# A change to a kernel

A Trainium2 kernel in raw Bass. Each change is traced through the code before it is run; then its result is given, and at the end why.

## The inputs

The reference program's inputs, by name, type and shape:

~~~text
x: float32 [128, 64, 128]
ctx_1024: float32 [128, 64, 128]
L0_attn_Wq: float32 [128, 128]
L0_attn_Wk: float32 [128, 128]
L0_attn_Wv: float32 [128, 128]
L0_attn_Wo: float32 [128, 128]
L0_attn_omega: float32 [128, 64]
L0_attn_W1: float32 [128, 512]
L0_attn_b1: float32 [512]
L0_attn_W2: float32 [512, 128]
L0_attn_b2: float32 [128]
L0_attn_gamma: float32 [128]
L0_attn_beta: float32 [128]
L0_xattn_Wq: float32 [128, 128]
L0_xattn_Wk: float32 [128, 128]
L0_xattn_Wv: float32 [128, 128]
L0_ffn_wf: float32 [128, 128]
L0_ffn_uf: float32 [128, 128]
L0_ffn_bf: float32 [128]
L0_ffn_wi: float32 [128, 128]
L0_ffn_ui: float32 [128, 128]
L0_ffn_bi: float32 [128]
L0_ffn_wc: float32 [128, 128]
L0_ffn_uc: float32 [128, 128]
L0_ffn_bc: float32 [128]
L0_ffn_wo: float32 [128, 128]
L0_ffn_uo: float32 [128, 128]
L0_ffn_bo: float32 [128]
L0_ffn_in_c: float32 [128]
~~~

## The kernel

This version passes the check below. Parts that the changes do not touch are left out, as marked.

~~~python
from contextlib import ExitStack
import numpy as np
import concourse.bass as bass
from concourse import mybir
F32 = mybir.dt.float32
F32R = mybir.dt.float32r
BF16 = mybir.dt.bfloat16
ALU = mybir.AluOpType
ACT = mybir.ActivationFunctionType
AX = mybir.AxisListType
P = 128
SEQS, SEQ, D = 128, 64, 128
TOKENS = SEQS * SEQ
T = 2
BT = T * P
NB = TOKENS // BT
STEPS = BT // SEQ
HEADS, DH, M = 2, 64, 128
FC = 4
VW = D + 1
GT = 4
NG = TOKENS // (GT * P)
FEAT_EPS = 1e-6
LN_EPS = 1e-5
ATTN_LN_EPS = 1e6
GAMMA, THETA, SCALE_BASE = 0.96875, 10000.0, 512.0
W_COLS = [("aq_T", D), ("ak_T", D), ("av_T", D), ("ao", D), ("omega_T", M), ("aq", D), ("ak", D),
          ("w1", FC * P), ("w2", FC * P), ("b1", FC), ("gamma", 1), ("beta", 1), ("b2", D),
          ("rq", D), ("rk", D), ("rv", D), ("wf", D), ("wi", D), ("wc", D),
          ("uf", D), ("ui", D), ("uc", D), ("wo", D), ("uo", D), ("c0", 1)]
C_COLS = [("ident", P), ("causal", P), ("decay", P), ("q_cos", SEQ), ("q_sin", SEQ),
          ("k_cos", SEQ), ("k_sin", SEQ), ("part", 3)]
def offsets(cols):
    at, where = 0, {}
    for name, n in cols:
        where[name] = (at, at + n)
        at += n
    return where, at
def program(nc, x_rows, x_cols, ctx_cols, weights, bias_rows, consts, out):
    wat, wn = offsets(W_COLS)
    cat, cn = offsets(C_COLS)
    LAST = NB + 3
    LOOP0 = 4
    def live(b):
        return not isinstance(b, int) or 0 <= b < NB
    def nth(b, per, k):
        return b * per + k
    with ExitStack() as ctx:
        def sb(name, shape, dt=F32):
            return ctx.enter_context(nc.sbuf_tensor(name, shape, dt))
        def sem(name):
            return ctx.enter_context(nc.semaphore(name))
        wts = sb("wts", [P, wn])
        con = sb("con", [P, cn])
        bias_in = sb("bias_in", [3, 4 * D])
        bias_rest = sb("bias_rest", [3, 4 * D])
# ... lines 57 to 64 left out
        sw_hi = sb("sw_hi", [P, split_n], F32R)
        sw_lo = sb("sw_lo", [P, split_n], F32R)
# ... lines 67 to 71 left out
        def w(name):
            return wts[:, wat[name][0]:wat[name][1]]
        def s(name, of):
            return of[:, split_at[name][0]:split_at[name][1]]
        def c(name):
            return con[:, cat[name][0]:cat[name][1]]
        ident = c("ident")
        def turned(table):
            return c(table).unsqueeze(1).broadcast_to([P, STEPS, SEQ])
# ... lines 81 to 94 left out
        feat = sb("feat", [P, T, 4 * M])
# ... lines 96 to 121 left out
        x2_hi = sb("x2_hi", [P, BT], F32R)
        x2_lo = sb("x2_lo", [P, BT], F32R)
# ... lines 124 to 130 left out
        gain = sb("gain", [P, SEQ])
        x2_all = sb("x2_all", [P, TOKENS])
        x2T_all = sb("x2T_all", [P, TOKENS])
        state2 = sb("state2", [P, 2, SEQ])
        add_row = sb("add_row", [P, D])
        add_hi = sb("add_hi", [P, D], F32R)
        add_lo = sb("add_lo", [P, D], F32R)
        ident_r = sb("ident_r", [P, P], F32R)
        e_h = sb("e_h", [P, 2, GT * D])
        e_st = sb("e_st", [P, 4, GT, 6])
        e_mv = sb("e_mv", [P, 4, GT, 2])
        e_ve = sb("e_ve", [P, 4, GT])
        e_rs = sb("e_rs", [P, 4, GT])
        GATE = ctx.enter_context(nc.psum_tensor("gate_banks", [P, 1024], F32))
        bank = [None, None] + [ctx.enter_context(nc.psum_tensor(f"bank{n}", [P, 512], F32)) for n in range(2, 5)]
        pair = ctx.enter_context(nc.psum_tensor("banks56", [P, 2, 512], F32))
        bank += [pair[:, 0, :], pair[:, 1, :], ctx.enter_context(nc.psum_tensor("bank7", [P, 512], F32))]
        Z = [bank[2], bank[4]]
        VQ = [bank[3], bank[5]]
        NORM_T, Q, HID, FEAT_T = bank[6], bank[3], [bank[6], bank[7]], [bank[2], bank[4]]
        RSC, Y, ASC, ROUT, K, V = bank[5], bank[3], bank[6], bank[7], bank[2], bank[4]
        NUM, X1_T, X2_T = [bank[5], bank[6]], bank[3], bank[7]
        OUT_Z = [bank[3], bank[4]]
        w_in, xT_in, xa_in, xb_in, ctx_in = (sem(n) for n in ("w_in", "xT_in", "xa_in", "xb_in", "ctx_in"))
        prep_mm, prep_dve, prep_pool, prep_chain = (sem(n) for n in ("prep_mm", "prep_dve", "prep_pool", "prep_chain"))
        (proj_mm, gatex_mm, step_mm, norm_T, q_mm, hid_mm, feat_T, rsc_mm, y_mm, asc_mm,
         rout_mm, k_mm, v_mm, num_mm, x1_T, x2_T) = (sem(n) for n in (
             "proj_mm", "gatex_mm", "step_mm", "norm_T", "q_mm", "hid_mm", "feat_T",
             "rsc_mm", "y_mm", "asc_mm", "rout_mm", "k_mm", "v_mm", "num_mm", "x1_T", "x2_T"))
        (xhi_a, chi_a, sq_a, val_a, exp_a, nhi_a, hid_a, featT_a, v_a, x1T_a, x1hi_a, x2T_a,
         tanh_a, k_a) = (sem(n) for n in (
             "xhi_a", "chi_a", "sq_a", "val_a", "exp_a", "nhi_a", "hid_a", "featT_a", "v_a", "x1T_a",
             "x1hi_a", "x2T_a", "tanh_a", "k_a"))
        (top_v, max_v, bias_v, parts_v, state_v, un_v, qmul_v, rw_v, s1_v, aw_v, s2_v, x1_v,
         den_v, rden_v, u0_v, u_v, x2_v, nlo_v) = (sem(n) for n in (
             "top_v", "max_v", "bias_v", "parts_v", "state_v", "un_v", "qmul_v", "rw_v",
             "s1_v", "aw_v", "s2_v", "x1_v", "den_v", "rden_v", "u0_v", "u_v", "x2_v",
             "nlo_v"))
        st_v = [sem(f"st{n}_v") for n in range(3)]
        mv_v = [sem(f"mv{n}_v") for n in range(3)]
        ve_p = [sem(f"ve{n}_p") for n in range(3)]
        rs_p = [sem(f"rs{n}_p") for n in range(3)]
        q_p, kmul_p, k_p, xb_p, keep_p, xlo_p, clo_p, x1lo_p, x2lo_p = (sem(n) for n in (
            "q_p", "kmul_p", "k_p", "xb_p", "keep_p", "xlo_p", "clo_p", "x1lo_p", "x2lo_p"))
        (f_st2, f_add_mm, f_add, f_hi, f_lo, f_z, f_tanh, f_s, f_sp, f_st, f_mv, f_ve, f_rs, f_o) = (
            sem(n) for n in ("f_st2", "f_add_mm", "f_add", "f_hi", "f_lo", "f_z", "f_tanh", "f_s", "f_sp",
                             "f_st", "f_mv", "f_ve", "f_rs", "f_o"))
        stored = [sem("f_out0"), sem("f_out1")]
        def group(of, g, t0=0, t1=GT):
            return of[:, bass.ds(g * (GT * D) + t0 * D, (t1 - t0) * D)]
        block = ctx.enter_context(nc.Block())
        @block.sync
        def _(sp):
            sp.dma_start(wts[:], weights).then_inc(w_in, 16)
            sp.dma_start(con[:], consts).then_inc(w_in, 16)
            sp.dma_start(bias_in[:], bias_rows).then_inc(w_in, 16)
            def step(j):
                if live(j):
                    b = j
                    if live(b - 1):
                        sp.wait_ge(xlo_p, nth(b - 1, 1, 1))
                    sp.dma_start(xT[:], x_cols[bass.ds(b, 1), :, :].rearrange("o p n -> (o p) n")
                                 ).then_inc(xT_in, 16)
                if live(j - 1):
                    b = j - 1
                    if live(b - 1):
                        sp.wait_ge(u_v, nth(b - 1, 1, 1))
                    sp.dma_start(x_attn[:].rearrange("p t d -> p (t d)"),
                                 x_rows[bass.ds(b, 1), :, :].rearrange("o p n -> (o p) n")
                                 ).then_inc(xa_in, 16)
                if live(j - 2):
                    b = j - 2
                    if live(b - 1):
                        sp.wait_ge(xb_p, nth(b - 1, 1, 1))
                    sp.dma_start(x_mlp[:].rearrange("p t d -> p (t d)"),
                                 x_rows[bass.ds(b, 1), :, :].rearrange("o p n -> (o p) n")
                                 ).then_inc(xb_in, 16)
                    if live(b - 1):
                        sp.wait_ge(v_mm, nth(b - 1, 1, 1))
                    sp.dma_start(ctxT[:], ctx_cols[bass.ds(b, 1), :, :].rearrange("o p n -> (o p) n")
                                 ).then_inc(ctx_in, 16)
            for j in range(LOOP0):
                step(j)
            with sp.Fori(LOOP0, NB) as j:
                step(j)
            for j in range(NB, NB + 2):
                step(j)
            def store(g, odd):
                sp.wait_ge(f_o, g + 1)
                sp.dma_start(out[bass.ds(g, 1), :, :].rearrange("o p n -> (o p) n"),
                             group(x2_all, g)).then_inc(stored[odd], 16)
            with sp.Fori(0, NG - 1, 2) as g:
                store(g, 0)
                store(g + 1, 1)
            for odd in range(2):
                sp.wait_ge(stored[odd], 16 * (NG // 2))
        @block.tensor
        def _(pe):
            pe.wait_ge(w_in, 48)
            for h in range(HEADS):
                r = slice(DH * h, DH * h + DH)
                pe.matmul(bank[2 + h][:, 0:P], w("aq_T")[r, :], w("omega_T")[r, :], start=True, stop=True)
                pe.matmul(bank[2 + h][:, P:2 * P], w("ak_T")[r, :], w("omega_T")[r, :], start=True, stop=True)
                pe.matmul(bank[2 + h][:, 2 * P:3 * P], w("av_T")[r, :], w("ao")[r, :],
                          start=True, stop=True).then_inc(prep_mm, 1)
            for f in range(FC):
                mm = pe.matmul(bank[4][:, f:f + 1], w("w1")[:, f * P:(f + 1) * P], w("beta"), start=True, stop=True)
            mm.then_inc(prep_mm, 1)
            pe.wait_ge(prep_dve, 1)
            pe.wait_ge(prep_pool, 1)
            def three(dst, lhs_lo, lhs_hi, rhs_lo, rhs_hi, start=True):
                pe.matmul(dst, lhs_lo, rhs_hi, start=start, stop=False, skip_group_check=not start)
                pe.matmul(dst, lhs_hi, rhs_lo, start=False, stop=False, skip_group_check=not start)
                return pe.matmul(dst, lhs_hi, rhs_hi, start=False, stop=True, skip_group_check=not start)
            def front(b, t):
                if t == 0:
                    pe.wait_ge(xhi_a, nth(b, 1, 1))
                    pe.wait_ge(xlo_p, nth(b, 1, 1))
                if live(b - 2) and t == 0:
                    pe.wait_ge(k_a, nth(b - 2, 1, 1))
                    pe.wait_ge(x1hi_a, nth(b - 2, 1, 1))
                if live(b - 2) and t == 1:
                    pe.wait_ge(v_a, nth(b - 2, 1, 1))
                if live(b - 1) and t == 1:
                    pe.wait_ge(u_v, nth(b - 1, 1, 1))
                r = slice(t * P, (t + 1) * P)
                w_lo, w_hi = s("front", sw_lo), s("front", sw_hi)
                three(Z[t][:], x_lo[:, r], x_hi[:, r], w_lo[:, 0:512], w_hi[:, 0:512])
                three(VQ[t][:], x_lo[:, r], x_hi[:, r], w_lo[:, 512:1024], w_hi[:, 512:1024]).then_inc(proj_mm, 1)
            def gates_x(b):
                pe.wait_ge(x2T_a, nth(b, 1, 1))
                pe.wait_ge(x2lo_p, nth(b, 1, 1))
                if live(b - 1):
                    pe.wait_ge(tanh_a, nth(b - 1, STEPS, STEPS))
                for g in range(3):
                    pe.matmul(GATE[:, g * BT:(g + 1) * BT], bias_parts[:, g * D:(g + 1) * D], ones3[:],
                              start=(g != 1), stop=False, skip_group_check=True)
                for g in range(3):
                    r = slice(g * D, (g + 1) * D)
                    three(GATE[:, g * BT:(g + 1) * BT], s("gate_w", sw_lo)[:, r], s("gate_w", sw_hi)[:, r],
                          x2_lo[:], x2_hi[:], start=False)
            def step(b, k):
                pe.wait_ge(state_v, nth(b, STEPS, k + 1))
                for g in range(3):
                    at = g * BT + k * SEQ
                    mm = pe.matmul(GATE[:, at:at + SEQ], gate_u[:, g, :], state[:],
                                   start=False, stop=True, skip_group_check=True)
                mm.then_inc(step_mm, 1)
            def turn(dst, src, done):
                for t in range(T):
                    mm = pe.transpose(dst[:, t * P:(t + 1) * P], src[:, t, :], ident)
                mm.then_inc(done, 1)
            def body(i):
                if live(i):
                    front(i, 0)
                if live(i - 3):
                    gates_x(i - 3)
                    step(i - 3, 0)
                if live(i - 1):
                    pe.wait_ge(un_v, nth(i - 1, 1, 1))
                    turn(NORM_T, u_n, norm_T)
                if live(i):
                    front(i, 1)
                if live(i - 2):
                    pe.wait_ge(x1lo_p, nth(i - 2, 1, 1))
                    if live(i):
                        pe.wait_ge(sq_a, nth(i, T, 1))
                        pe.wait_ge(val_a, nth(i, T, 1))
                    three(Q[:, 0:BT], s("rq", sw_lo), s("rq", sw_hi), x1_lo[:], x1_hi[:])
                    three(Q[:, BT:2 * BT], s("rq_rot", sw_lo), s("rq_rot", sw_hi), x1_lo[:],
                          x1_hi[:]).then_inc(q_mm, 1)
                if live(i - 1):
                    pe.wait_ge(nhi_a, nth(i - 1, 1, 1))
                    pe.wait_ge(nlo_v, nth(i - 1, 1, 1))
                    for f in range(FC):
                        r = slice(f * P, (f + 1) * P)
                        mm = three(HID[f // 2][:, (f % 2) * BT:(f % 2 + 1) * BT], s("w1", sw_lo)[:, r],
                                   s("w1", sw_hi)[:, r], n_lo[:], n_hi[:])
                        if f % 2 == 1:
                            mm.then_inc(hid_mm, 1)
                if live(i - 3):
                    step(i - 3, 1)
                if live(i):
                    for t in range(T):
                        pe.wait_ge(exp_a, nth(i, T, t + 1))
                        for j in range(4):
                            mm = pe.transpose(FEAT_T[t][:, j * P:(j + 1) * P],
                                              feat[:, t, j * M:(j + 1) * M], ident)
                        mm.then_inc(feat_T, 1)
                if live(i - 2):
                    pe.wait_ge(q_p, nth(i - 2, 1, 1))
                    pe.wait_ge(k_p, nth(i - 2, 1, 1))
                    if live(i):
                        pe.wait_ge(sq_a, nth(i, T, 2))
                        pe.wait_ge(val_a, nth(i, T, 2))
                    for t in range(T):
                        r = slice(t * P, (t + 1) * P)
                        mm = pe.matmul(RSC[:, r], kT[:, r], qT[:, r], start=True, stop=True)
                    mm.then_inc(rsc_mm, 1)
                if live(i - 1):
                    pe.wait_ge(hid_a, nth(i - 1, FC, FC))
                    for t in range(T):
                        for f in range(FC):
                            mm = pe.matmul(Y[:, t * P:(t + 1) * P], hidden[:, f, t * P:(t + 1) * P],
                                           w("w2")[:, f * P:(f + 1) * P], start=(f == 0), stop=(f == FC - 1))
                    mm.then_inc(y_mm, 1)
                if live(i):
                    pe.wait_ge(featT_a, nth(i, T, T))
                    for t in range(T):
                        for h in range(HEADS):
                            at = (t * HEADS + h) * P
                            mm = pe.matmul(ASC[:, at:at + P], featT[:, t, (HEADS + h) * P:(HEADS + h + 1) * P],
                                           featT[:, t, h * P:(h + 1) * P], start=True, stop=True)
                    mm.then_inc(asc_mm, 1)
                if live(i - 2):
                    pe.wait_ge(rw_v, nth(i - 2, 1, 1))
                    pe.wait_ge(v_a, nth(i - 2, 1, 1))
                    for t in range(T):
                        mm = pe.matmul(ROUT[:, t * P:(t + 1) * P], ret_w[:, t, :], rv[:, t, :],
                                       start=True, stop=True)
                    mm.then_inc(rout_mm, 1)
                if live(i - 3):
                    step(i - 3, 2)
                if live(i - 1):
# ... lines 355 to 359 left out
                    for t in range(T):
                        mm = pe.matmul(V[:, t * P:(t + 1) * P], ctxT[:, t * P:(t + 1) * P], w("rv"),
                                       start=True, stop=True)
                    mm.then_inc(v_mm, 1)
                if live(i):
                    pe.wait_ge(aw_v, nth(i, 1, 1))
                    pe.wait_ge(val_a, nth(i, T, T))
                    for t in range(T):
                        for h in range(HEADS):
                            mm = pe.matmul(NUM[t][:, h * VW:(h + 1) * VW], attn_w[:, t, h * P:(h + 1) * P],
                                           values[:, t, h, :], start=True, stop=True)
                        mm.then_inc(num_mm, 1)
                if live(i - 1):
                    pe.wait_ge(x1_v, nth(i - 1, 1, 1))
                    turn(X1_T, x1, x1_T)
                if live(i - 3):
                    step(i - 3, 3)
                if live(i - 2):
                    pe.wait_ge(x2_v, nth(i - 2, 1, 1))
                    turn(X2_T, x2, x2_T)
            for i in range(LOOP0):
                body(i)
            with pe.Fori(LOOP0, NB - 1, 2) as i:
                body(i)
                body(i + 1)
            for i in range(NB, LAST):
                body(i)
            pe.wait_ge(f_st2, 2)
            pe.matmul(bank[2][:, 0:D], ones3[:, 0:P], bias_parts[:, 3 * D:4 * D], start=True, stop=False)
            pe.matmul(bank[2][:, 0:D], state2[:].rearrange("p a b -> p (a b)"), out_u[:],
                      start=False, stop=True).then_inc(f_add_mm, 1)
            pe.wait_ge(f_hi, 1)
            pe.wait_ge(f_lo, 1)
            def output(g, odd):
                if g >= 2:
                    pe.wait_ge(f_tanh, g - 1)
                for part in (add_lo, add_hi):
                    pe.matmul(OUT_Z[odd][:].rearrange("p (t d) -> p t d", t=GT), ident_r[:],
                              part[:].unsqueeze(1).broadcast_to([P, GT, D]),
                              start=(part is add_lo), stop=False, skip_group_check=True)
                for t in range(GT):
                    mm = pe.matmul(OUT_Z[odd][:, t * D:(t + 1) * D], x2T_all[:, (g * GT + t) * P:(g * GT + t + 1) * P], w("wo"),
                                   start=False, stop=True, skip_group_check=True)
                mm.then_inc(f_z, 1)
            for g in range(NG):
                output(g, g % 2)
        @block.scalar
        def _(act):
            act.wait_ge(w_in, 48)
            act.wait_ge(prep_dve, 1)
            def squares(b, t):
                act.wait_ge(proj_mm, nth(b, T, t + 1))
                act.activation(qk_sq[:, t, :], VQ[t][:, 2 * P:4 * P], ACT.Square).then_inc(sq_a, 1)
                if live(b - 1):
                    act.wait_ge(num_mm, nth(b - 1, T, t + 1))
                act.activation(values[:, t, :, 0:D], VQ[t][:, 0:2 * P].rearrange("p (h d) -> p h d", h=HEADS),
                               ACT.Copy).then_inc(val_a, 1)
            def features(b, t):
                act.wait_ge(bias_v, nth(b, T, t + 1))
                for j in range(4):
                    ins = act.activation(feat[:, t, j * M:(j + 1) * M], Z[t][:, j * P:(j + 1) * P], ACT.Exp,
                                         bias=z_bias[:, t, j:j + 1])
                ins.then_inc(exp_a, 1)
            def tanh(b, k):
                act.wait_ge(step_mm, nth(b, STEPS, k + 1))
                view = GATE[:, 0:3 * BT].rearrange("p (g n) -> p g n", g=3)
                act.activation(gates[:], view[:, :, k * SEQ:(k + 1) * SEQ], ACT.Tanh).then_inc(tanh_a, 1)
            def x_part(b):
                act.wait_ge(xT_in, nth(b, 16, 16))
                if live(b - 1):
                    act.wait_ge(proj_mm, nth(b - 1, T, T))
                act.activation(x_hi[:], xT[:], ACT.Copy).then_inc(xhi_a, 1)
            def relu(b, f):
                act.wait_ge(hid_mm, nth(b, 2, f // 2 + 1))
                act.activation(hidden[:, f, :], HID[f // 2][:, (f % 2) * BT:(f % 2 + 1) * BT], ACT.Relu,
                               bias=b1[:, f:f + 1]).then_inc(hid_a, 1)
            def body(i):
                if isinstance(i, int) and i == 0:
                    x_part(0)
                if live(i):
                    squares(i, 0)
                    features(i, 0)
                if live(i - 3):
                    tanh(i - 3, 0)
                if live(i - 1):
                    act.wait_ge(norm_T, nth(i - 1, 1, 1))
                    act.activation(n_hi[:], NORM_T[:, 0:BT], ACT.Copy).then_inc(nhi_a, 1)
                if live(i):
                    squares(i, 1)
                if live(i - 1):
                    relu(i - 1, 0)
                    relu(i - 1, 1)
                if live(i):
                    features(i, 1)
                if live(i - 1):
                    relu(i - 1, 2)
                    relu(i - 1, 3)
                if live(i - 3):
                    tanh(i - 3, 1)
                if live(i):
                    for t in range(T):
                        act.wait_ge(feat_T, nth(i, T, t + 1))
                        act.activation(featT[:, t, :], FEAT_T[t][:], ACT.Copy, bias=FEAT_EPS,
                                       scale=float(M) ** -0.5).then_inc(featT_a, 1)
                if not (isinstance(i, int) and not live(i + 1)):
                    x_part(i + 1)
                if live(i - 1):
                    act.wait_ge(ctx_in, nth(i - 1, 16, 16))
                    if live(i - 2):
                        act.wait_ge(k_mm, nth(i - 2, 1, 1))
                    act.activation(ctx_hi[:], ctxT[:], ACT.Copy).then_inc(chi_a, 1)
                if live(i - 3):
                    tanh(i - 3, 2)
                if live(i - 1):
                    act.wait_ge(k_mm, nth(i - 1, 1, 1))
                    if live(i - 2):
                        act.wait_ge(kmul_p, nth(i - 2, 1, 1))
                    act.activation(k_two[:], K[:], ACT.Copy).then_inc(k_a, 1)
                    act.wait_ge(v_mm, nth(i - 1, 1, 1))
                    act.activation(rv[:].rearrange("p t d -> p (t d)"), V[:, 0:BT], ACT.Copy).then_inc(v_a, 1)
                    act.wait_ge(x1_T, nth(i - 1, 1, 1))
                    act.activation(x1T[:], X1_T[:, 0:BT], ACT.Copy).then_inc(x1T_a, 1)
                    act.activation(x1_hi[:], X1_T[:, 0:BT], ACT.Copy).then_inc(x1hi_a, 1)
                if live(i - 3):
                    tanh(i - 3, 3)
                if live(i - 2):
                    act.wait_ge(x2_T, nth(i - 2, 1, 1))
                    act.activation(x2_hi[:], X2_T[:, 0:BT], ACT.Copy)
                    act.activation(x2T_all[:, bass.ds((i - 2) * BT, BT)], X2_T[:, 0:BT], ACT.Copy).then_inc(x2T_a, 1)
            for i in range(LOOP0):
                body(i)
            with act.Fori(LOOP0, NB - 3, 2) as i:
                body(i)
                body(i + 1)
            for i in range(NB - 2, LAST):
                body(i)
            def last(g, odd, first):
                act.wait_ge(f_z, g + 1)
                if not first:
                    act.wait_ge(f_s, g - 1)
                    act.wait_ge(f_sp, g - 1)
                act.activation(e_h[:, odd, :], OUT_Z[odd][:], ACT.Tanh).then_inc(f_tanh, 1)
            last(0, 0, True)
            last(1, 1, True)
            with act.Fori(2, NG - 1, 2) as g:
                last(g, 0, False)
                last(g + 1, 1, False)
        @block.vector
        def _(dve):
            for t in range(T):
                nc.vector.memset(values[:, t, :, D:VW], 1.0)
            dve.memset(ones3[:], 1.0)
            dve.memset(minus_half[:], -0.5)
            dve.memset(ln_eps[:, 0, :], ATTN_LN_EPS)
            dve.memset(ln_eps[:, 1, :], LN_EPS)
            dve.wait_ge(w_in, 48)
            for name in ("rq", "rk"):
                src = w(name).rearrange("p (n two) -> p n two", two=2)
                dst = s(name + "_rot", sw).rearrange("p (n two) -> p n two", two=2)
                dve.tensor_scalar(dst[:, :, 0], src[:, :, 1], -1.0, None, ALU.mult)
                dve.tensor_copy(dst[:, :, 1], src[:, :, 0])
                dve.tensor_copy(s(name, sw), w(name))
            dve.tensor_scalar(s("w1", sw), w("w1"), w("gamma"), None, ALU.mult)
            for g, name in enumerate(("wf", "wi", "wc")):
                dve.tensor_scalar(s("gate_w", sw)[:, g * D:(g + 1) * D], w(name), 0.5 if g < 2 else 1.0, None, ALU.mult)
# ... lines 525 to 534 left out
            pick = c("part")[0:3, :]
            dve.tensor_scalar(bias_sum[:], bias_piece[:, 0, :], pick[:, 0:1], None, ALU.mult).then_inc(prep_chain, 1)
            dve.wait_ge(prep_chain, 6)
            dve.scalar_tensor_tensor(bias_sum[:], bias_piece[:, 1, :], pick[:, 1:2], bias_sum[:], ALU.mult,
# ... lines 539 to 546 left out
            dve.wait_ge(prep_chain, 9)
            dve.tensor_scalar(state[:], state[:], w("c0"), None, ALU.mult).then_inc(state_v, 1)
            dve.wait_ge(prep_mm, HEADS + 1)
            fw = s("front", sw)
# ... lines 551 to 559 left out
            dve.wait_ge(prep_chain, 10)
            dve.tensor_copy(sw_hi[:], sw[:]).then_inc(prep_chain, 1)
            dve.wait_ge(prep_chain, 11)
            dve.tensor_tensor(sw_lo[:], sw[:], sw_hi[:].bitcast(F32), ALU.subtract).then_inc(prep_dve, 1)
            dve.wait_ge(prep_pool, 1)
            half_scale2 = -0.5 * float(DH) ** -0.5
            def z_tops(b, t):
                dve.wait_ge(proj_mm, nth(b, T, t + 1))
                dve.tensor_reduce(z_top[:, t, :], Z[t][:].rearrange("p (j m) -> p j m", j=4), AX.X, ALU.max)
                dve.wait_ge(sq_a, nth(b, T, t + 1))
                dve.tensor_reduce(sq_sum[:, t, :], qk_sq[:, t, :].rearrange("p (j d) -> p j d", j=4), AX.X,
                                  ALU.add).then_inc(top_v, 1)
            def z_maxima(b, t):
                dve.wait_ge(top_v, nth(b, T, t + 1))
                dve.scalar_tensor_tensor(z_max[:, t, :], sq_sum[:, t, :], half_scale2, z_top[:, t, :],
                                         ALU.mult, ALU.add).then_inc(max_v, 1)
            def z_biases(b, t):
                dve.wait_ge(max_v, nth(b, T, t + 1))
                dve.scalar_tensor_tensor(z_bias[:, t, :], sq_sum[:, t, :], half_scale2, z_max[:, t, :],
                                         ALU.mult, ALU.subtract).then_inc(bias_v, 1)
            def cell_keep(b, k):
                dve.wait_ge(tanh_a, nth(b, STEPS, k + 1))
                dve.scalar_tensor_tensor(keep[:], gates[:, 0, :], 1.0, state[:], ALU.add, ALU.mult)
            def cell_gain(b, k):
                dve.scalar_tensor_tensor(gain[:], gates[:, 1, :], 1.0, gates[:, 2, :], ALU.add,
                                         ALU.mult).then_inc(parts_v, 1)
            def cell_state(b, k):
                dve.wait_ge(parts_v, nth(b, STEPS, k + 1))
                dve.scalar_tensor_tensor(state[:], keep[:], 0.5, gain[:], ALU.mult, ALU.add).then_inc(state_v, 1)
            def row_stats(n, src, b):
                for t in range(T):
                    ins = dve.bn_stats(st[n][:, t, :], src[:, t, :])
                ins.then_inc(st_v[n], 1)
            def mean_var(n, b):
                if isinstance(b, int):
                    dve.wait_ge(st_v[n], nth(b, 1, 1))
                for t in range(T):
                    ins = dve.bn_aggr(mv[n][:, t, :], st[n][:, t, :])
                ins.then_inc(mv_v[n], 1)
            def normalise(n, dst, src, b, t, done):
                if t == 0:
                    dve.wait_ge(rs_p[n], nth(b, 1, 1))
                ins = dve.tensor_scalar(dst[:, t, :], src[:, t, :], mv[n][:, t, 0:1], rstd[n][:, t:t + 1],
                                        ALU.subtract, ALU.mult)
                if t == T - 1:
                    ins.then_inc(done, 1)
            three_dims = "p (s n) -> p s n"
            def body(i):
                if live(i):
                    z_tops(i, 0)
# ... lines 610 to 633 left out
                if live(i - 2):
                    dve.tensor_tensor(q_s[:].rearrange(three_dims, s=STEPS),
                                      Q[:, BT:2 * BT].rearrange(three_dims, s=STEPS),
                                      turned("q_sin"), ALU.mult).then_inc(qmul_v, 1)
                if live(i):
                    z_biases(i, 1)
# ... lines 640 to 643 left out
                if live(i - 2):
                    dve.wait_ge(rsc_mm, nth(i - 2, 1, 1))
                    dve.tensor_tensor(ret_w[:], RSC[:, 0:BT].rearrange("p (t n) -> p t n", t=T),
                                      c("decay").unsqueeze(1).broadcast_to([P, T, P]),
                                      ALU.mult).then_inc(rw_v, 1)
                if live(i - 1):
                    dve.wait_ge(y_mm, nth(i - 1, 1, 1))
# ... lines 651 to 655 left out
                if live(i):
                    dve.wait_ge(asc_mm, nth(i, 1, 1))
                    dve.tensor_tensor(attn_w[:].rearrange("p t (h n) -> p (t h) n", h=HEADS),
                                      ASC[:].rearrange("p (j n) -> p j n", j=T * HEADS),
                                      c("causal").unsqueeze(1).broadcast_to([P, T * HEADS, P]),
                                      ALU.mult).then_inc(aw_v, 1)
                if live(i - 2):
                    dve.wait_ge(rout_mm, nth(i - 2, 1, 1))
# ... lines 664 to 689 left out
                if live(i):
# ... lines 691 to 697 left out
                    for t in range(T):
                        dve.scalar_tensor_tensor(u[:, t, :], NUM[t][:, 0:D], rden[:, t, 0:1], x_attn[:, t, :],
                                                 ALU.mult, ALU.add).then_inc(u0_v, 1)
                    for t in range(T):
                        dve.wait_ge(u0_v, nth(i, T, t + 1))
                        ins = dve.scalar_tensor_tensor(u[:, t, :], NUM[t][:, VW:VW + D], rden[:, t, 1:2], u[:, t, :],
                                                       ALU.mult, ALU.add)
                    ins.then_inc(u_v, 1)
                    dve.wait_ge(u_v, nth(i, 1, 1))
                    row_stats(0, u, i)
                if live(i - 3):
                    cell_keep(i - 3, 3)
                    if live(i):
                        dve.wait_ge(st_v[0], nth(i, 1, 1))
                    cell_gain(i - 3, 3)
                if live(i):
                    mean_var(0, i)
                if live(i - 3):
                    cell_state(i - 3, 3)
            for i in range(LOOP0):
                body(i)
            with dve.Fori(LOOP0, NB - 1, 2) as i:
                body(i)
                body(i + 1)
            for i in range(NB, LAST):
                body(i)
            dve.wait_ge(state_v, STEPS * NB + 1)
            for n in range(2):
                dve.tensor_copy(state2[:, n, :], state[:]).then_inc(f_st2, 1)
            dve.wait_ge(f_add_mm, 1)
            dve.tensor_copy(ident_r[:], ident)
            dve.wait_ge(keep_p, NB)
            dve.tensor_copy(add_row[:], bank[2][:, 0:D]).then_inc(f_add, 1)
            dve.wait_ge(f_add, 1)
            dve.tensor_copy(add_hi[:], add_row[:]).then_inc(f_hi, 1)
            dve.wait_ge(f_hi, 1)
            dve.tensor_tensor(add_lo[:], add_row[:], add_hi[:].bitcast(F32), ALU.subtract).then_inc(f_lo, 1)
            def residual(g, odd, stats_too):
                dve.wait_ge(f_tanh, g + 1)
                if stats_too:
                    dve.wait_ge(f_st, g)
                dve.tensor_tensor(group(x2_all, g, 0, GT - 1), group(x2_all, g, 0, GT - 1),
                                  e_h[:, odd, 0:(GT - 1) * D], ALU.add).then_inc(f_s, 1)
            def moments(g, n):
                for t in range(GT):
                    ins = dve.bn_aggr(e_mv[:, n, t, :], e_st[:, n, t, :])
                ins.then_inc(f_mv, 1)
            def scaled(g, n):
                dve.wait_ge(f_rs, g + 1)
                for t in range(GT):
                    ins = dve.tensor_scalar(group(x2_all, g, t, t + 1), group(x2_all, g, t, t + 1),
                                            e_mv[:, n, t, 0:1], e_rs[:, n, t:t + 1], ALU.subtract, ALU.mult)
                ins.then_inc(f_o, 1)
            def summed(g, n):
                for t in range(GT):
                    ins = dve.bn_stats(e_st[:, n, t, :], group(x2_all, g, t, t + 1))
                ins.then_inc(f_st, 1)
            def stage(g, n):
                residual(g, n % 2, n > 0 or not isinstance(g, int) or g > 0)
                if not isinstance(g, int) or g >= 1:
                    moments(g - 1, (n - 1) % 4)
                dve.wait_ge(f_s, g + 1)
                dve.wait_ge(f_sp, g + 1)
                if not isinstance(g, int) or g >= 2:
                    scaled(g - 2, (n - 2) % 4)
                summed(g, n)
            for g in range(4):
                stage(g, g)
            with dve.Fori(4, NG - 3, 4) as g:
                for n in range(4):
                    stage(g + n, n)
            dve.wait_ge(f_st, NG)
            moments(NG - 1, 3)
            scaled(NG - 2, 2)
            scaled(NG - 1, 3)
        @block.gpsimd
        def _(pool):
            pool.wait_ge(w_in, 48)
            for g, un_ in enumerate(("uf", "ui", "uc")):
                half = 0.5 if g < 2 else 1.0
                pool.tensor_scalar(gate_u[:, g, :], w(un_), 0.5 * half, 1.0, ALU.mult, ALU.mult)
            pool.tensor_scalar(out_u[:], w("uo"), 0.5, 1.0, ALU.mult, ALU.mult).then_inc(prep_pool, 1)
            pool.wait_ge(prep_dve, 1)
            def root(n, b):
                pool.wait_ge(mv_v[n], nth(b, 1, 1))
                pool.tensor_tensor(ve[n][:], mv[n][:, :, 1], ln_eps[:, min(n, 1), 0:T], ALU.add).then_inc(ve_p[n], 1)
                pool.wait_ge(ve_p[n], nth(b, 1, 1))
                pool.tensor_tensor(rstd[n][:], ve[n][:], minus_half[:, 0:T], ALU.pow).then_inc(rs_p[n], 1)
            def x_part(b):
                pool.wait_ge(xhi_a, nth(b, 1, 1))
                pool.tensor_tensor(x_lo[:], xT[:], x_hi[:].bitcast(F32), ALU.subtract).then_inc(xlo_p, 1)
            def keys(b):
                pool.wait_ge(k_a, nth(b, 1, 1))
                three_dims = "p (s n) -> p s n"
                pool.tensor_tensor(k_c[:].rearrange(three_dims, s=STEPS), k_two[:, 0:BT].rearrange(three_dims, s=STEPS),
                                   turned("k_cos"), ALU.mult)
                pool.tensor_tensor(k_s[:].rearrange(three_dims, s=STEPS),
                                   k_two[:, BT:2 * BT].rearrange(three_dims, s=STEPS),
                                   turned("k_sin"), ALU.mult).then_inc(kmul_p, 1)
                pool.wait_ge(kmul_p, nth(b, 1, 1))
                pool.tensor_tensor(kT[:], k_c[:], k_s[:], ALU.add).then_inc(k_p, 1)
            def body(i):
                if isinstance(i, int) and i == 0:
                    x_part(0)
                if live(i - 2):
                    keys(i - 2)
                if live(i - 1):
                    b = i - 1
                    pool.wait_ge(xb_in, nth(b, 16, 16))
                    if live(b - 1):
                        pool.wait_ge(s1_v, nth(b - 1, 1, 1))
                    pool.tensor_tensor(x_mlp_b[:], x_mlp[:], w("b2").unsqueeze(1).broadcast_to([P, T, D]),
                                       ALU.add).then_inc(xb_p, 1)
                if live(i - 2):
                    pool.wait_ge(qmul_v, nth(i - 2, 1, 1))
                    pool.tensor_tensor(qT[:], q_c[:], q_s[:], ALU.add).then_inc(q_p, 1)
                if not (isinstance(i, int) and not live(i + 1)):
                    x_part(i + 1)
                if live(i - 1):
                    pool.wait_ge(chi_a, nth(i - 1, 1, 1))
                    pool.tensor_tensor(ctx_lo[:], ctxT[:], ctx_hi[:].bitcast(F32), ALU.subtract).then_inc(clo_p, 1)
                    root(1, i - 1)
                if live(i - 2):
                    root(2, i - 2)
                if live(i - 1):
                    pool.wait_ge(x1hi_a, nth(i - 1, 1, 1))
                    pool.tensor_tensor(x1_lo[:], x1T[:], x1_hi[:].bitcast(F32), ALU.subtract).then_inc(x1lo_p, 1)
                if live(i - 2):
                    pool.wait_ge(x2T_a, nth(i - 2, 1, 1))
                    pool.tensor_tensor(x2_lo[:], x2T_all[:, bass.ds((i - 2) * BT, BT)], x2_hi[:].bitcast(F32),
                                       ALU.subtract).then_inc(x2lo_p, 1)
                if live(i):
                    root(0, i)
                if live(i - 2):
                    pool.wait_ge(x2_v, nth(i - 2, 1, 1))
                    pool.tensor_copy(x2_all[:, bass.ds((i - 2) * BT, BT)],
                                     x2[:].rearrange("p t d -> p (t d)")).then_inc(keep_p, 1)
            for i in range(LOOP0):
                body(i)
            with pool.Fori(LOOP0, NB - 3, 2) as i:
                body(i)
                body(i + 1)
            for i in range(NB - 2, LAST):
                body(i)
            def residual(g, odd):
                pool.wait_ge(f_tanh, g + 1)
                pool.tensor_tensor(group(x2_all, g, GT - 1, GT), group(x2_all, g, GT - 1, GT),
                                   e_h[:, odd, (GT - 1) * D:GT * D], ALU.add).then_inc(f_sp, 1)
            def rooted(g, n):
                pool.wait_ge(f_mv, g + 1)
                pool.tensor_tensor(e_ve[:, n, :], e_mv[:, n, :, 1], ln_eps[:, 1, :], ALU.add).then_inc(f_ve, 1)
                pool.wait_ge(f_ve, g + 1)
                pool.tensor_tensor(e_rs[:, n, :], e_ve[:, n, :], minus_half[:], ALU.pow).then_inc(f_rs, 1)
            pool.wait_ge(keep_p, NB)
            residual(0, 0)
            for g in range(1, 5):
                residual(g, g % 2)
                rooted(g - 1, g - 1)
            with pool.Fori(5, NG - 3, 4) as g:
                for n in range(4):
                    residual(g + n, (n + 1) % 2)
# ... lines 859 to 868 left out
    scale = vec[None, :] ** (pos / f(SCALE_BASE))[:, None]
# ... lines 870 to 878 left out
    part = np.zeros((P, 3), f)
# ... lines 880 to 883 left out
def kernel(**inputs):
# ... lines 885 to 890 left out
    pack = {
# ... lines 892 to 895 left out
        "beta": a["L0_attn_beta"][:, None], "b2": np.tile(a["L0_attn_b2"][None, :], (P, 1)),
# ... lines 897 to 903 left out
    arrays = {
        "x_rows": blocks(a["x"]), "x_cols": columns(a["x"]), "ctx_cols": columns(a["ctx_1024"]),
        "weights": np.concatenate([pack[n] for n, _ in W_COLS], axis=1),
        "bias_rows": np.tile(rows[None, :], (3, 1)),
# ... lines 908 to 911 left out
    args = [nc.dram_tensor(k, v.shape, F32, kind="ExternalInput").ap() for k, v in arrays.items()]
    out = nc.dram_tensor("out", (NG, P, GT * D), F32, kind="ExternalOutput").ap()
# ... lines 914 to 918 left out
~~~

## The check

Each version is built for the chip and then run in the instruction-level simulator with its race detector on. The run must end, and the outputs must be finite and agree with the reference within bounds. A version can fail by a data race, a semaphore race, a deadlock, NaN or inf, wrong values, a read of memory that it has not written, or a refusal by the build. The simulator fills memory that was never written with NaN and refuses most reads of bytes that still belong to an earlier tile.

## Change 1, to the kernel above

~~~diff
--- before.py
+++ after.py
@@ -19,6 +19,7 @@
 FC = 4
 VW = D + 1
 GT = 4
+GV = 1
 NG = TOKENS // (GT * P)
 FEAT_EPS = 1e-6
 LN_EPS = 1e-5
@@ -41,6 +42,9 @@
     cat, cn = offsets(C_COLS)
     LAST = NB + 3
     LOOP0 = 4
+    U = 4
+    LOOP1 = LOOP0 + (NB - LOOP0) // U * U
+    AHEAD1 = LOOP0 + (NB - 1 - LOOP0) // U * U
     def live(b):
         return not isinstance(b, int) or 0 <= b < NB
     def nth(b, per, k):
@@ -141,6 +145,7 @@
         e_mv = sb("e_mv", [P, 4, GT, 2])
         e_ve = sb("e_ve", [P, 4, GT])
         e_rs = sb("e_rs", [P, 4, GT])
+        e_nb = sb("e_nb", [P, 4, GT])
         GATE = ctx.enter_context(nc.psum_tensor("gate_banks", [P, 1024], F32))
         bank = [None, None] + [ctx.enter_context(nc.psum_tensor(f"bank{n}", [P, 512], F32)) for n in range(2, 5)]
         pair = ctx.enter_context(nc.psum_tensor("banks56", [P, 2, 512], F32))
@@ -172,9 +177,9 @@
         rs_p = [sem(f"rs{n}_p") for n in range(3)]
         q_p, kmul_p, k_p, xb_p, keep_p, xlo_p, clo_p, x1lo_p, x2lo_p = (sem(n) for n in (
             "q_p", "kmul_p", "k_p", "xb_p", "keep_p", "xlo_p", "clo_p", "x1lo_p", "x2lo_p"))
-        (f_st2, f_add_mm, f_add, f_hi, f_lo, f_z, f_tanh, f_s, f_sp, f_st, f_mv, f_ve, f_rs, f_o) = (
+        (f_st2, f_add_mm, f_add, f_hi, f_lo, f_z, f_tanh, f_s, f_sp, f_st, f_mv, f_ve, f_rs, f_nb, f_o, f_oa) = (
             sem(n) for n in ("f_st2", "f_add_mm", "f_add", "f_hi", "f_lo", "f_z", "f_tanh", "f_s", "f_sp",
-                             "f_st", "f_mv", "f_ve", "f_rs", "f_o"))
+                             "f_st", "f_mv", "f_ve", "f_rs", "f_nb", "f_o", "f_oa"))
         stored = [sem("f_out0"), sem("f_out1")]
         def group(of, g, t0=0, t1=GT):
             return of[:, bass.ds(g * (GT * D) + t0 * D, (t1 - t0) * D)]
@@ -217,6 +222,7 @@
                 step(j)
             def store(g, odd):
                 sp.wait_ge(f_o, g + 1)
+                sp.wait_ge(f_oa, g + 1)
                 sp.dma_start(out[bass.ds(g, 1), :, :].rearrange("o p n -> (o p) n"),
                              group(x2_all, g)).then_inc(stored[odd], 16)
             with sp.Fori(0, NG - 1, 2) as g:
@@ -258,17 +264,18 @@
                 three(Z[t][:], x_lo[:, r], x_hi[:, r], w_lo[:, 0:512], w_hi[:, 0:512])
                 three(VQ[t][:], x_lo[:, r], x_hi[:, r], w_lo[:, 512:1024], w_hi[:, 512:1024]).then_inc(proj_mm, 1)
             def gates_x(b):
-                pe.wait_ge(x2T_a, nth(b, 1, 1))
-                pe.wait_ge(x2lo_p, nth(b, 1, 1))
                 if live(b - 1):
                     pe.wait_ge(tanh_a, nth(b - 1, STEPS, STEPS))
                 for g in range(3):
                     pe.matmul(GATE[:, g * BT:(g + 1) * BT], bias_parts[:, g * D:(g + 1) * D], ones3[:],
                               start=(g != 1), stop=False, skip_group_check=True)
-                for g in range(3):
-                    r = slice(g * D, (g + 1) * D)
-                    three(GATE[:, g * BT:(g + 1) * BT], s("gate_w", sw_lo)[:, r], s("gate_w", sw_hi)[:, r],
-                          x2_lo[:], x2_hi[:], start=False)
+                pe.wait_ge(x2T_a, nth(b, 1, 1))
+                for part, moving in ((sw_lo, x2_hi), (sw_hi, x2_lo), (sw_hi, x2_hi)):
+                    if moving is x2_lo:
+                        pe.wait_ge(x2lo_p, nth(b, 1, 1))
+                    for g in range(3):
+                        pe.matmul(GATE[:, g * BT:(g + 1) * BT], s("gate_w", part)[:, g * D:(g + 1) * D], moving[:],
+                                  start=False, stop=(part is sw_hi and moving is x2_hi), skip_group_check=True)
             def step(b, k):
                 pe.wait_ge(state_v, nth(b, STEPS, k + 1))
                 for g in range(3):
@@ -280,6 +287,11 @@
                 for t in range(T):
                     mm = pe.transpose(dst[:, t * P:(t + 1) * P], src[:, t, :], ident)
                 mm.then_inc(done, 1)
+            def turn_features(b, t):
+                pe.wait_ge(exp_a, nth(b, T, t + 1))
+                for j in range(4):
+                    mm = pe.transpose(FEAT_T[t][:, j * P:(j + 1) * P], feat[:, t, j * M:(j + 1) * M], ident)
+                mm.then_inc(feat_T, 1)
             def body(i):
                 if live(i):
                     front(i, 0)
@@ -311,12 +323,7 @@
                 if live(i - 3):
                     step(i - 3, 1)
                 if live(i):
-                    for t in range(T):
-                        pe.wait_ge(exp_a, nth(i, T, t + 1))
-                        for j in range(4):
-                            mm = pe.transpose(FEAT_T[t][:, j * P:(j + 1) * P],
-                                              feat[:, t, j * M:(j + 1) * M], ident)
-                        mm.then_inc(feat_T, 1)
+                    turn_features(i, 0)
                 if live(i - 2):
                     pe.wait_ge(q_p, nth(i - 2, 1, 1))
                     pe.wait_ge(k_p, nth(i - 2, 1, 1))
@@ -327,6 +334,8 @@
                         r = slice(t * P, (t + 1) * P)
                         mm = pe.matmul(RSC[:, r], kT[:, r], qT[:, r], start=True, stop=True)
                     mm.then_inc(rsc_mm, 1)
+                if live(i):
+                    turn_features(i, 1)
                 if live(i - 1):
                     pe.wait_ge(hid_a, nth(i - 1, FC, FC))
                     for t in range(T):
@@ -379,10 +388,10 @@
                     turn(X2_T, x2, x2_T)
             for i in range(LOOP0):
                 body(i)
-            with pe.Fori(LOOP0, NB - 1, 2) as i:
-                body(i)
-                body(i + 1)
-            for i in range(NB, LAST):
+            with pe.Fori(LOOP0, LOOP1 - U + 1, U) as i:
+                for n in range(U):
+                    body(i + n)
+            for i in range(LOOP1, LAST):
                 body(i)
             pe.wait_ge(f_st2, 2)
             pe.matmul(bank[2][:, 0:D], ones3[:, 0:P], bias_parts[:, 3 * D:4 * D], start=True, stop=False)
@@ -488,22 +497,32 @@
                     act.activation(x2T_all[:, bass.ds((i - 2) * BT, BT)], X2_T[:, 0:BT], ACT.Copy).then_inc(x2T_a, 1)
             for i in range(LOOP0):
                 body(i)
-            with act.Fori(LOOP0, NB - 3, 2) as i:
+            with act.Fori(LOOP0, AHEAD1 - U + 1, U) as i:
+                for n in range(U):
+                    body(i + n)
+            for i in range(AHEAD1, LAST):
                 body(i)
-                body(i + 1)
-            for i in range(NB - 2, LAST):
-                body(i)
-            def last(g, odd, first):
+            def last(g, n, scaled):
                 act.wait_ge(f_z, g + 1)
-                if not first:
-                    act.wait_ge(f_s, g - 1)
+                if scaled:
+                    act.wait_ge(f_nb, g - 1)
                     act.wait_ge(f_sp, g - 1)
-                act.activation(e_h[:, odd, :], OUT_Z[odd][:], ACT.Tanh).then_inc(f_tanh, 1)
-            last(0, 0, True)
-            last(1, 1, True)
-            with act.Fori(2, NG - 1, 2) as g:
-                last(g, 0, False)
-                last(g + 1, 1, False)
+                act.activation(e_h[:, n % 2, :], OUT_Z[n % 2][:], ACT.Tanh).then_inc(f_tanh, 1)
+                if scaled:
+                    scale(g - 2, (n - 2) % 4)
+            def scale(g, n):
+                for t in range(GV, GT):
+                    ins = act.activation(group(x2_all, g, t, t + 1), group(x2_all, g, t, t + 1), ACT.Identity,
+                                         bias=e_nb[:, n, t:t + 1], scale=e_rs[:, n, t:t + 1])
+                ins.then_inc(f_oa, 1)
+            for g in range(4):
+                last(g, g, g >= 2)
+            with act.Fori(4, NG - 3, 4) as g:
+                for n in range(4):
+                    last(g + n, n, True)
+            for g in range(NG - 2, NG):
+                act.wait_ge(f_nb, g + 1)
+                scale(g, g % 4)
         @block.vector
         def _(dve):
             for t in range(T):
@@ -716,10 +735,10 @@
                     cell_state(i - 3, 3)
             for i in range(LOOP0):
                 body(i)
-            with dve.Fori(LOOP0, NB - 1, 2) as i:
-                body(i)
-                body(i + 1)
-            for i in range(NB, LAST):
+            with dve.Fori(LOOP0, LOOP1 - U + 1, U) as i:
+                for n in range(U):
+                    body(i + n)
+            for i in range(LOOP1, LAST):
                 body(i)
             dve.wait_ge(state_v, STEPS * NB + 1)
             for n in range(2):
@@ -744,7 +763,9 @@
                 ins.then_inc(f_mv, 1)
             def scaled(g, n):
                 dve.wait_ge(f_rs, g + 1)
-                for t in range(GT):
+                dve.scalar_tensor_tensor(e_nb[:, n, :], e_mv[:, n, :, 0], -1.0, e_rs[:, n, :],
+                                         ALU.mult, ALU.mult).then_inc(f_nb, 1)
+                for t in range(GV):
                     ins = dve.tensor_scalar(group(x2_all, g, t, t + 1), group(x2_all, g, t, t + 1),
                                             e_mv[:, n, t, 0:1], e_rs[:, n, t:t + 1], ALU.subtract, ALU.mult)
                 ins.then_inc(f_o, 1)
@@ -834,10 +855,10 @@
                                      x2[:].rearrange("p t d -> p (t d)")).then_inc(keep_p, 1)
             for i in range(LOOP0):
                 body(i)
-            with pool.Fori(LOOP0, NB - 3, 2) as i:
-                body(i)
-                body(i + 1)
-            for i in range(NB - 2, LAST):
+            with pool.Fori(LOOP0, AHEAD1 - U + 1, U) as i:
+                for n in range(U):
+                    body(i + n)
+            for i in range(AHEAD1, LAST):
                 body(i)
             def residual(g, odd):
                 pool.wait_ge(f_tanh, g + 1)
~~~

### Trace

1. Hunks in order.
   - `GV = 1`; `U = 4`, `LOOP1`, `AHEAD1`: loop bounds.
   - `e_nb` `[P, 4, GT]` in SBUF, 64 bytes per partition; semaphores `f_nb`, `f_oa`.
   - `store`: extra wait on `f_oa`.
   - `gates_x`: bias matmuls into `GATE` move ahead of the `x2T_a` and `x2lo_p` waits; the three split products are reordered.
   - `turn_features`: t=0 before the `RSC` matmuls, t=1 after them (bank2, bank4, bank5).
   - PE, ACT, DVE and Pool block loops unrolled by 4.
   - ACT tail: `last` waits on `f_nb` in place of `f_s`, then runs `scale` on columns t=1..3 of group g-2.
   - DVE `scaled`: writes `e_nb`, then handles t=0 only.

2. Bounds. TOKENS = 8192, BT = 256, so NB = 32, NG = 16, STEPS = 4. LOOP1 = 4 + 28 = 32 and AHEAD1 = 4 + 27//4*4 = 28. The old `Fori(LOOP0, NB - 1, 2)` ran 4, 6, ..., 30. PE and DVE now take i = 4, 8, ..., 28 with n = 0..3, covering 4..31, then 32, 33, 34. ACT and Pool take 4, 8, ..., 24, covering 4..27, then Python integers 28..34. At i = 31 the test `not live(i + 1)` is still made on an integer, so `x_part(32)` is not issued. Inside the loop the largest lookahead is block 28. Every block is issued once. This closes.

3. Semaphores by name: 5 input, 4 prep, 16, 14, 18, 12 in the per-layer-norm lists, 9, 16 final and 2 stored make 96. The Trainium skill's overview gives 256 per core. The SBUF growth is 64 bytes.

4. `gates_x`. Could an early bias matmul overwrite gates not yet read? `pe.wait_ge(tanh_a, nth(b - 1, STEPS, STEPS))` still stands first, so for b = 1 all four tanh reads of block 0 are complete. `bias_parts` and `ones3` are behind `prep_dve`. With g = 0 starting bank 0, g = 1 not starting, and g = 2 starting the second bank, the bits are as before; the PSUM page says such a later write overwrites where the bit is clear and accumulates where it is set. The products follow with `start=False`. `x2_hi` is read after `x2T_a`, and `x2_lo` after `x2lo_p`. ACT rewrites `x2_hi` for b+1 only after `tanh(b, 3)`, which waits for the final `step_mm` of b, later than `gates_x(b)` on PE. This is ordered.

5. Feature transposes. Does moving RSC ahead of t=1 create a cycle? RSC needs `q_p`, `k_p`, `sq_a` and `val_a`. `k_a(i-2)` was made in the preceding ACT body; `squares(i, 1)` comes before ACT waits on `feat_T`. The `q_s` multiply comes before `z_biases(i, 1)` on DVE, and `q_p` on Pool waits for nothing printed that comes from `feat_T(i, 1)`. Lines 610 to 633 of DVE are left out. However, the old t=1 transpose already needed `z_biases(i, 1)`, which stands after that multiply, so the multiply could not depend on that transpose. Bank5's old readers are covered by `sq_a` and `val_a`; bank4's by `exp_a(i, 2)`, whose bias follows the DVE maximum. This closes.

6. New operands. `e_nb` is written by DVE `scalar_tensor_tensor` from SBUF `e_mv` and `e_rs` of `[P, GT]`. ACT takes `[P, 1]` scale and bias, which the ScalarE page allows as pointer operands. Identity(scale·x + bias) with bias = -mean·rstd equals `(x - mean) * rstd`. DVE incremented `f_nb` on the writing instruction, after waiting `f_rs`. The formula is sound.

7. Did `f_nb` replace `f_s` safely for `e_h`? `tanh(g)` overwrites `e_h[:, g % 2]`, read by DVE `residual(g-2)` and Pool. `f_nb >= g - 1` means `scaled(g-2)` has passed its bias write, and that stands well after `residual(g-2)`. As ordering it is stronger than before. The question is whether it can be reached in time.

8. Trace the tail from the start on ACT. `last(0, 0, False)` waits `f_z >= 1`, runs tanh, `f_tanh = 1`. `last(1, 1, False)` gives `f_tanh = 2`. `last(2, 2, True)` then executes `act.wait_ge(f_z, 3)` followed by `act.wait_ge(f_nb, g - 1)`, that is `f_nb >= 1`, before its Tanh.

9. The same on DVE, where `stage` is unchanged and fully printed.
   - `stage(0, 0)`: `residual` waits `f_tanh >= 1`, no moments, `f_s` and `f_sp >= 1`, no `scaled`, then `summed(0)`.
   - `stage(1, 1)`: `f_tanh >= 2`, `f_st >= 1`, `moments(0)`, `f_s` and `f_sp >= 2`, no `scaled` because g is 1, then `summed(1)`.
   - `stage(2, 2)`: first instruction is `dve.wait_ge(f_tanh, g + 1)`, that is `f_tanh >= 3`. Only after `residual(2)`, `moments(1)` and two more waits does `scaled(0, 0)` come, which holds the first `f_nb` increment.

10. Can anything else raise either semaphore? `f_nb` is incremented only in `scaled`. The only `scaled` calls are `scaled(g - 2, ...)` in `stage` and the two after the loop. `f_tanh` is incremented only in `last`, once per group. ACT therefore holds at `f_nb` 0 needing 1, with `f_tanh` at 2; DVE holds at `f_tanh` 2 needing 3. The VectorE and ScalarE queues are strict FIFO by the PSUM page, so neither passes its wait. The old `f_s >= 1` was met in `stage(0)`; that is why the old pairing progressed.

11. The other engines. Pool `residual(2, 0)` waits `f_tanh >= 3` as well and stops. PE `output(4, 0)` waits `f_tanh >= 3` and stops after four groups. SP `store(0, 0)` waits `f_o >= 1`, never raised. None depends on timing.

12. Remaining places. Had it advanced, `scale(g-2)` would read t=1,2 from DVE and t=3 from Pool: `f_nb` and `f_sp` cover those, and `summed(g-2)` precedes `scaled(g-2)` on DVE. The closing loop waits `f_nb` of 15 and 16 with slots 2 and 3, which matches. `store` waits on both writers. No race is met earlier.

13. Weighing: the block loops look sound on the printed lines, and the one fault is a cycle certain on every schedule. ACT `last(2)` waits for DVE `scaled(0)`, which stands behind `residual(2)`, which waits for the tanh of `last(2)`. The forecast is a deadlock at group 2 of the output phase.

Verdict before the run: it deadlocks (chance of passing: 2 in 100).

### Result

The version deadlocked.

~~~text
DeadlockException: Deadlock detected!
simulate(): machine quiescent with 49 timeline(s) still parked — deadlock:
  core 0 I-122: parked on SemWait { wait: SyncWait { sync_type: semaphore, id: 192, ant_name: Some("f_o"), wait_mode: sem_ge_reg, wait_value: None, wait_reg: Some("SP_tmp_119") }, receive_overhead_ns: 0 }
  core 0 I-1331: parked on SemWait { wait: SyncWait { sync_type: semaphore, id: 184, ant_name: Some("f_tanh"), wait_mode: sem_ge_imm, wait_value: Some(3), wait_reg: None }, receive_overhead_ns: 29 }
  core 0 I-2242: parked on SemWait { wait: SyncWait { sync_type: semaphore, id: 191, ant_name: Some("f_nb"), wait_mode: sem_ge_imm, wait_value: Some(1), wait_reg: None }, receive_overhead_ns: 4 }
[cut]
~~~

## Trying a fix

Steps 8 to 10 found this fault: the cut message shows `f_nb` parked needing 1, `f_tanh` needing 3, and `f_o` on SP. One repair frees `e_h` using an earlier count, `f_s`, and places the `f_nb` wait after Tanh, before `scale`, where its operands are needed.

~~~diff
--- before.py
+++ after.py
@@ -506,8 +506,9 @@
                 act.wait_ge(f_z, g + 1)
                 if scaled:
-                    act.wait_ge(f_nb, g - 1)
+                    act.wait_ge(f_s, g - 1)
                     act.wait_ge(f_sp, g - 1)
                 act.activation(e_h[:, n % 2, :], OUT_Z[n % 2][:], ACT.Tanh).then_inc(f_tanh, 1)
                 if scaled:
+                    act.wait_ge(f_nb, g - 1)
                     scale(g - 2, (n - 2) % 4)
             def scale(g, n):
~~~

Tanh of group g now needs only residuals of g-2, so `stage(g)` reaches `scaled(g - 2)` and releases `scale`. Slot reuse of `e_nb` and `e_rs` four groups later lies behind a later Tanh, which follows the scaling on ACT. The closing `f_nb` counts 15 and 16 are reached if the left-out Pool tail still roots the last group. The remaining risk is a fault in the reordered block loops or the `Identity` operands that the deadlock hid. Chance of passing: 90 in 100.

The patched version passed the check.

The run confirms that the deadlock is gone and the check passes; the patched version was not run on a chip. The patch cures the fault and keeps ACT's share of the scaling. "Tanh of group g now needs only residuals of g-2" is too narrow: `act.wait_ge(f_z, g + 1)` stands too. The closing `f_nb` counts rested on left-out Pool lines, as the forecast said. The block-loop hunks were not tested alone.

## Why change 1 failed

A wait can be met only if its increment does not stand behind something that the wait itself holds back. The PSUM page of the Trainium skill makes the ScalarE and VectorE queues strict FIFO, so neither engine can pass its wait. Before the change the Tanh waited for `f_s` and `f_sp` of group g - 2, both raised by residuals that need no later Tanh. A chip would hang too; not run.

The trace in hindsight. The forecast was right. Steps 8 to 10 decided it and hold, and the message shows the `f_o` wait named in step 11. The recount gives 96 semaphores, NB = 32, NG = 16, LOOP1 = 32 and AHEAD1 = 28.

Step 5 partly rested on left-out DVE lines 610 to 633, argued from the order of the old transposes. The patched version keeps the block loops and the reordered RSC and passes. The trace named no second fault, and the run showed none.

To carry over. When a software-pipelined tail moves part of a late stage onto the engine that feeds the pipeline, run the first trips on both queues. Check that the producer of the new semaphore value does not stand behind a wait for anything that the new wait holds back, directly or through another engine.
